# A change to a kernel

A Trainium2 kernel in raw Bass. Each change is traced through the code before it is run; then its result is given, and at the end why.

## The inputs

The reference program's inputs, by name, type and shape:

~~~text
x: float32 [32, 64, 256]
cond_1024: float32 [32, 256]
L0_cond_W: float32 [256, 512]
L0_cond_b: float32 [256]
L0_cond_alpha: float32 [256]
L0_ffn_W_A: float32 [8, 64, 256]
L0_ffn_W_B: float32 [8, 512, 64]
L0_ffn_W_up: float32 [8, 512, 256]
L0_ffn_W_down: float32 [8, 256, 512]
L1_cond_Wx: float32 [256, 256]
L1_cond_Wh: float32 [256, 256]
L1_cond_b: float32 [256]
L1_ffn_w1: float32 [1024, 256]
L1_ffn_w2: float32 [256, 1024]
~~~

## The kernel

This version passes the check below. Parts that the changes do not touch are left out, as marked.

~~~python
import numpy as np
import concourse.bass as bass
from concourse import mybir
from contextlib import ExitStack
F32 = mybir.dt.float32
F16 = mybir.dt.float16
I32 = mybir.dt.int32
ALU = mybir.AluOpType
ACT = mybir.ActivationFunctionType
AXX = mybir.AxisListType.X
P = 128
BATCH, STEPS, D = 32, 64, 256
KT = D // P
E, R, F = 8, 64, 512
FT = F // P
HID = 4 * D
HT = HID // P
NTOK = BATCH * STEPS
TILES = NTOK // P
SPT = P // BATCH
STILES = 2 * NTOK // P + E - 1
BIG = 3.0e38
EPS = 1e-5
ROUND = 1536.0
def live(t, count=TILES):
    return not isinstance(t, int) or 0 <= t < count
def later(n):
    return not isinstance(n, int) or n >= 1
def adaln_ffn(nc, x_fm, x_tm, h0_fm, w0, b0, alpha, wa, wb, wup, wdn, w1c, b1c, w1, w2, out):
    hs_dram = nc.dram_tensor("hs_rows", (NTOK, 2 * D), F16, kind="Internal").ap()
    y_dram = nc.dram_tensor("y_rows", (STILES * P, D), F32, kind="Internal").ap()
    ctx = ExitStack()
    with ctx:
        def sb(name, shape, dt=F32):
            return ctx.enter_context(nc.sbuf_tensor(name, shape, dt))
        def sem(name):
            return ctx.enter_context(nc.semaphore(name))
        ident = sb("ident", [P, P], F16)
        ones = sb("ones", [P, P], F16)
        before = sb("before", [P, P], F16)
# ... lines 41 to 47 left out
        z_hi = sb("z_hi", [P, KT, NTOK], F16)
# ... lines 49 to 56 left out
        stage = [sb(f"stage{i}", [P, 4096]) for i in range(2)]
        rows = stage[1][:, :].rearrange("p (t d) -> p t d", t=TILES)
        wa_s = sb("wa_s", [P, 2, KT, E, P], F16)
        wb_s = sb("wb_s", [P, E, F], F16)
        wup_s = sb("wup_s", [P, 2, KT, E, F], F16)
        wdn_s = sb("wdn_s", [P, 2, FT, E, D], F16)
# ... lines 63 to 85 left out
        both = sb("both", [P, E, TILES], F16)
# ... lines 87 to 99 left out
        slot_hi = sb("slot_hi", [P, 2, TILES])
        slot_lo = sb("slot_lo", [P, 2, TILES])
        le = sb("le", [P, STILES, E])
        tile_exp = sb("tile_exp", [P, STILES])
        tile_exp_i = sb("tile_exp_i", [P, STILES], I32)
        token_of = sb("token_of", [P, STILES], I32)
        root = sb("root", [P, 2, TILES])
        root_q = sb("root_q", [P, 2, TILES])
# ... lines 108 to 110 left out
        xs = [sb(f"xs{i}", [P, 2 * D], F16) for i in range(2)]
        xt = [sb(f"xt{i}", [P, 2, KT, P], F16) for i in range(2)]
        gh_s = sb("gh_s", [P, 2, P], F16)
        silu = sb("silu", [P, FT, P])
        act = sb("act", [P, FT, P])
        act_hi = [sb(f"act_hi{i}", [P, FT, P], F16) for i in range(2)]
        act_lo = [sb(f"act_lo{i}", [P, FT, P], F16) for i in range(2)]
        xa = sb("xa", [P, D])
        x1_s = sb("x1_s", [P, 2, D], F16)
        x1t = sb("x1t", [P, 2, KT, P], F16)
# ... lines 121 to 141 left out
        bank = [ctx.enter_context(nc.psum_tensor(f"bank{i}", [P, 512], F32)) for i in range(8)]
        def fm(b, n=KT):
            return bank[b][:, 0:n * P].rearrange("p (k t) -> p k t", k=n)
        def fm16(b, n):
            return bank[b][:, 0:n * P // 2].bitcast(F16).rearrange("p (k t) -> p k t", k=n)
        s_const = sem("s_const")
        s_in = sem("s_in")
        s_z = [sem(f"s_z{i}") for i in range(4)]
        s_rows = sem("s_rows")
        s_stage = [sem(f"s_stage{i}") for i in range(2)]
        s_free = sem("s_free")
        s_w0 = sem("s_w0")
        s_pool = sem("s_pool")
        s_zs = sem("s_zs")
# ... lines 156 to 185 left out
        xt_ready = sem("xt_ready")
        gh_mm = sem("gh_mm")
        gh_hi_r = sem("gh_hi_r")
        gh_lo_r = sem("gh_lo_r")
        g_mm = sem("g_mm")
        silu_r = sem("silu_r")
        act_r = sem("act_r")
        act_hi_r = sem("act_hi_r")
        act_lo_r = sem("act_lo_r")
        y_mm = sem("y_mm")
        y_out = sem("y_out")
        y_st = [sem(f"y_st{i}") for i in range(2)]
        s_wsum = sem("s_wsum")
# ... lines 199 to 228 left out
        waited = sem("waited")
        block = ctx.enter_context(nc.Block())
        UPE = E * F
        def staged():
            st = lambda c, n: stage[c % 2][:, 0:n]
            lst = []
            lst.append(("wa", [(stage[0][:, 0:KT * E * R].rearrange("p (k n) -> p k n", k=KT),
                                wa.rearrange("(k p) n -> p k n", p=P))]))
            lst.append(("wb", [(stage[1][0:R, :], wb), (stage[1][R:P, :], wb)]))
            for k in range(KT):
                lst.append(("up", [(st(k, UPE), wup[k * P:(k + 1) * P, :])]))
            for k in range(2):
                lst.append(("dn", [(st(k, 4096).rearrange("p (k n) -> p k n", k=2),
                                    wdn[2 * k * P:(2 * k + 2) * P, :].rearrange("(k p) n -> p k n", p=P))]))
            return lst
        @block.sync
        def _(sp):
            sp.dma_start(wrec[:, 0:2], w0.rearrange("m (k p) n -> p m k n", p=P)).then_inc(s_in, 16)
            for c in range(2):
                for r in (0, 32):
                    sp.dma_start(bias_f[r:r + 1, c, :], (b0, b1c)[c].rearrange("(a n) -> a n", a=1)).then_inc(s_in, 16)
            sp.dma_start(h0[:, :, :], h0_fm.rearrange("(k p) b -> p k b", p=P)).then_inc(s_in, 16)
            with nc.allow_non_contiguous_dma(reason="two numbers per partition"):
                sp.dma_start(leak_in[:, :], alpha.rearrange("(k p) -> p k", p=P)).then_inc(s_in, 16)
            zq = NTOK // 4
            for c in range(4):
                sp.dma_start(z[:, :, c * zq:(c + 1) * zq],
                             x_fm[:, c * zq:(c + 1) * zq].rearrange("(k p) t -> p k t", p=P)).then_inc(s_z[c], 16)
                if c == 0:
                    for dst, src in staged()[0][1]:
                        sp.dma_start(dst, src).then_inc(s_stage[0], 16)
                    for dst, src in staged()[1][1]:
                        sp.dma_start(dst, src).then_inc(s_stage[1], 16)
            sp.dma_start(wrec[:, 2:4], w1c.rearrange("m (k p) n -> p m k n", p=P)).then_inc(s_rows, 16)
            for n, (_, loads) in enumerate(staged()):
                if n >= 2:
                    sp.wait_ge(s_free, n - 1)
                    for dst, src in loads:
                        sp.dma_start(dst, src).then_inc(s_stage[n % 2], 16)
            def store_rows(tile, par):
                sp.wait_ge(rows_out, tile + 1)
                sp.dma_start(hs_dram[bass.ds(tile * P, P), :], hs_out[par][:, :]).then_inc(rows_st[par], 16)
            store_rows(0, 0)
            with sp.Fori(0, (TILES - 2) // 2) as i:
                store_rows(2 * i + 1, 1)
                store_rows(2 * i + 2, 0)
            store_rows(TILES - 1, 1)
            sp.wait_ge(s_wts, 1)
            sp.dma_start(stage[0][:, 0:KT * HID].rearrange("p (k n) -> p k n", k=KT),
                         w1.rearrange("(k p) n -> p k n", p=P)).then_inc(s_stage[0], 16)
            sp.dma_start(stage[0][:, KT * HID:2 * KT * HID].rearrange("p (k n) -> p k n", k=HT),
                         w2.rearrange("(k p) n -> p k n", p=P)).then_inc(s_stage[0], 16)
            sp.dma_start(rows, x_tm.rearrange("(t p) d -> p t d", p=P)).then_inc(s_rows, 16)
            def store_y(j, par):
                sp.wait_ge(y_out, j + 1)
                sp.dma_start(y_dram[bass.ds(j * P, P), :], y_sb[par][:, :]).then_inc(y_st[par], 16)
            with sp.Fori(0, STILES // 2) as i:
                store_y(2 * i, 0)
                store_y(2 * i + 1, 1)
            store_y(STILES - 1, 0)
            def store_out(tile, par):
                sp.wait_ge(out_ready, tile + 1)
                sp.dma_start(out[bass.ds(tile * P, P), :], out_sb[par][:, :]).then_inc(out_st[par], 16)
            with sp.Fori(0, TILES // 2) as i:
                store_out(2 * i, 0)
                store_out(2 * i + 1, 1)
            sp.wait_ge(out_st[0], 16 * TILES // 2)
            sp.wait_ge(out_st[1], 16 * TILES // 2)
        @block.gpsimd
        def _(pool):
            own = [0]
            def then_wait(ins):
                own[0] += 1
                ins.then_inc(s_pool, 1)
                pool.wait_ge(s_pool, own[0])
            zq = TILES // 4
            def split_z(tile):
                cols = slice(tile * P, (tile + 1) * P)
                then_wait(pool.tensor_copy(z_hi[:, :, cols], z[:, :, cols]))
                pool.tensor_tensor(z_lo[:, :, cols], z[:, :, cols], z_hi[:, :, cols], ALU.subtract).then_inc(s_zs, 1)
            pool.memset(ident[:, :], 0.0).then_inc(s_pool, 1)
            pool.memset(before[:, :], 1.0).then_inc(s_pool, 1)
            pool.memset(ones[:, :], 1.0)
# ... lines 312 to 319 left out
                    pool.wait_ge(s_z[0], 16)
                split_z(tile)
            def split(hi, lo, src):
                then_wait(pool.tensor_copy(hi, src))
                return pool.tensor_tensor(lo, src, hi, ALU.subtract)
            pool.wait_ge(s_stage[0], 16)
            src = stage[0][:, 0:KT * E * R].rearrange("p (k e r) -> p k e r", k=KT, e=E)
            for k in range(KT):
                then_wait(pool.tensor_copy(wa_s[:, 0, k, :, 0:R], src[:, k]))
                then_wait(pool.tensor_tensor(wa_s[:, 1, k, :, 0:R], src[:, k], wa_s[:, 0, k, :, 0:R], ALU.subtract))
            for k in range(KT):
                for part in range(2):
                    ins = pool.tensor_copy(wa_s[:, part, k, :, R:P], wa_s[:, part, k, :, 0:R])
            ins.then_inc(s_wa, 1)
            pool.wait_ge(s_wa, 1)
            pool.sem_inc(s_free, 1)
            for tile in range(2, TILES):
                if tile % zq == 0:
                    pool.wait_ge(s_z[tile // zq], 16)
                split_z(tile)
            pool.wait_ge(s_stage[1], 32)
            then_wait(pool.tensor_copy(wb_s[:, :, :], stage[1][:, :].rearrange("p (e f) -> p e f", e=E)))
            then_wait(pool.tensor_tensor(wb_s[R:P, :, :], stage[1][R:P, :].rearrange("p (e f) -> p e f", e=E),
                                         wb_s[R:P, :, :], ALU.subtract))
            pool.sem_inc(s_free, 1)
            for k in range(KT):
                pool.wait_ge(s_stage[k], 32 if k == 0 else 48)
                src = stage[k][:, 0:UPE].rearrange("p (e f) -> p e f", e=E)
                then_wait(split(wup_s[:, 0, k], wup_s[:, 1, k], src))
                pool.sem_inc(s_free, 1)
            for k in range(2):
                pool.wait_ge(s_stage[k], 48 if k == 0 else 64)
                src = stage[k][:, :].rearrange("p (k e f) -> p k e f", k=2, e=E)
                for t in range(2):
                    then_wait(split(wdn_s[:, 0, 2 * k + t], wdn_s[:, 1, 2 * k + t], src[:, t]))
            pool.sem_inc(s_wts, 1)
            pool.iota(iota_slot[:, :], pattern=[[1, P]], base=0, channel_multiplier=0,
# ... lines 357 to 411 left out
            def quantise_hidden(t, par):
                pool.wait_ge(qs_ready, t + 1)
                if live(t - 1):
                    pool.wait_ge(hqt_mm, t)
                pool.sem_inc(waited, 1)
                pool.tensor_scalar(hq[:, :], hid[par][:, :], quant2[par][:, :], ROUND, ALU.mult, ALU.add
                                   ).then_inc(hq_ready, 1)
            def tanh_tile(k, par):
                if live(k + 1):
                    split_x1(k + 1)
                if live(k + 2):
                    gather_y(k + 2, par)
                if live(k - 2):
                    quantise_hidden(k - 2, par)
# ... lines 426 to 436 left out
        def _(sc):
            sc.wait_ge(s_h0, 1)
            sc.activation(warm[:, 0:1], leak[:, 0, 0:1], ACT.Sigmoid)
            def square(k, half):
                if half == 0:
                    sc.wait_ge(gate_mm, k)
                    if live(k - 2):
                        sc.wait_ge(score_done, k - 1)
                cols = slice(half * 256, (half + 1) * 256)
                sc.activation(sq[:, cols], bank[2][:, cols], ACT.Square).then_inc(sq_done, 1)
            def gate_tile(k, par):
                for s in range(SPT):
# ... lines 449 to 452 left out
                    sc.wait_ge(v_ready, n + 1)
                    sc.activation(h_hi[par][:, :, cols], v[:, :, :], ACT.Tanh).then_inc(hi_ready, 1)
                    sc.activation(h32[:, :, :], v[:, :, :], ACT.Tanh).then_inc(h_ready, 1)
                    if live(k - 1) and s >= 2:
# ... lines 457 to 467 left out
            sc.activation(mixw[:, 0, :], diff[:, :], ACT.Sigmoid)
            sc.activation(mixw[:, 1, :], diff[:, :], ACT.Sigmoid, scale=-1.0).then_inc(s_mix, 1)
            sc.activation(warm[:, 1:2], leak[:, 0, 0:1], ACT.Silu)
            def y_tile(j, par):
                sc.wait_ge(y_mm, j + 1)
                if live(j - 2, STILES):
                    sc.wait_ge(y_st[par], 8 * (j - par))
                sc.activation(y_sb[par][:, :], bank[6][:, 0:D], ACT.Copy).then_inc(y_out, 1)
            def expert_tile(j, par):
                sc.wait_ge(gh_mm, j + 1)
                if live(j - 1, STILES):
                    sc.wait_ge(g_mm, j)
                sc.activation(gh_s[:, 0, :], bank[1][:, 0:P], ACT.Copy).then_inc(gh_hi_r, 1)
                sc.wait_ge(g_mm, j + 1)
                if live(j - 1, STILES):
                    sc.wait_ge(act_r, j)
                sc.activation(silu[:, :, :], fm(2 + par, FT), ACT.Silu).then_inc(silu_r, 1)
                sc.wait_ge(act_r, j + 1)
                if live(j - 2, STILES):
                    sc.wait_ge(y_mm, j - 1)
                sc.activation(act_hi[par][:, :, :], act[:, :, :], ACT.Copy).then_inc(act_hi_r, 1)
                if live(j - 1, STILES):
                    y_tile(j - 1, 1 - par)
            for j in range(3):
                expert_tile(j, j % 2)
            with sc.Fori(0, (STILES - 3) // 2) as i:
                expert_tile(2 * i + 3, 1)
                expert_tile(2 * i + 4, 0)
            y_tile(STILES - 1, 0)
            sc.activation(warm[:, 2:3], leak[:, 0, 0:1], ACT.Gelu)
            def gelu(t, par, half):
                if half == 0:
                    sc.wait_ge(up_mm, t + 1)
                    sc.wait_ge(gs_ready, t + 1)
                    if live(t - 2):
                        sc.wait_ge(hq_ready, t - 1)
                sc.activation(hid[par][:, half * 512:(half + 1) * 512], bank[4 + half][:, :], ACT.Gelu,
                              scale=deq1[:, bass.ds(t, 1)]).then_inc(gelu_done, 1)
            def copy_hqt(t, half):
                if half == 0:
                    sc.wait_ge(hqt_mm, t + 1)
                    if live(t - 1):
                        sc.wait_ge(down_mm, t)
                sc.activation(hqt[:, half * 4:(half + 1) * 4, :], fm16(7, HT)[:, half * 4:(half + 1) * 4, :],
                              ACT.Copy, bias=-ROUND).then_inc(hqt_ready, 1)
            def tanh_tile(k, par):
                for s in range(SPT):
# ... lines 515 to 534 left out
        def _(pe):
# ... lines 536 to 563 left out
            def z_project(t, par, ft):
                tc = bass.ds(t * P, P)
                if ft == 0:
                    pe.wait_ge(s_zs, t + 1)
                project(t, par, ft, 1, 0, lambda kt: z_hi[:, kt, tc], lambda kt: z_lo[:, kt, tc])
            def rows_of(t, par):
                if live(t - 1):
                    pe.wait_ge(rows_out, t)
                for part, h in enumerate((h_hi[par], h_lo[par])):
                    for kt in range(KT):
                        ins = nc.tensor.transpose(fm16(3, 4)[:, part * KT + kt, :], h[:, kt, :], ident[:, :])
                ins.then_inc(rows_t, 1)
# ... lines 576 to 618 left out
            mm(bank[4][:, 0:P], before[:, :], sel, start=True, stop=True)
            mm(bank[5][:, 0:P], ones[:, :], sel, start=True, stop=True).then_inc(s_rank, 1)
            for c in range(2):
                pe.wait_ge(s_oh, c + 1)
                for t in range(TILES):
                    ins = mm(bank[0][:, 0:STILES], oh[c][:, t, :], id_tile[:, c, t, :],
                             start=c == 0 and t == 0, stop=c == 1 and t == TILES - 1)
            ins.then_inc(s_inv, 1)
            def load_expert(j):
                return pe.value_load(tile_exp_i[0:1, bass.ds(j, 1)], min_val=0, max_val=E - 1)
            def transposed_h(j, par):
                pe.wait_ge(gathered[par], 8 * (j - par) + 16)
                if live(j - 1, STILES):
                    pe.wait_ge(xt_ready, j)
                for c in range(2 * KT):
                    ins = nc.tensor.transpose(fm16(0, 4)[:, c, :], xs[par][:, c * P:(c + 1) * P], ident[:, :])
                ins.then_inc(xt_mm, 1)
            def w_slice(w, part, kt, e, cols):
                return w[:, part, kt, bass.ds(e, 1), cols].rearrange("p a n -> p (a n)")
            def down(j, par):
                e = load_expert(j)
                pe.wait_ge(act_hi_r, j + 1)
                pe.wait_ge(act_lo_r, j + 1)
                if live(j - 1, STILES):
                    pe.wait_ge(y_out, j)
                todo = [(ft, a, b) for ft in range(FT) for a, b in ((0, 0), (0, 1), (1, 0))]
                for n, (ft, a, b) in enumerate(todo):
                    ins = mm(bank[6][:, 0:D], (act_hi, act_lo)[a][par][:, ft, :],
                             w_slice(wdn_s, b, ft, e, slice(0, D)), start=n == 0, stop=n == len(todo) - 1)
                ins.then_inc(y_mm, 1)
            def expert_tile(j, par):
                e = load_expert(j)
                pe.wait_ge(xt_ready, j + 1)
                if live(j - 1, STILES):
                    pe.wait_ge(gh_lo_r, j)
                todo = [(kt, a, b) for kt in range(KT) for a, b in ((0, 0), (0, 1), (1, 0))]
                for n, (kt, a, b) in enumerate(todo):
                    ins = mm(bank[1][:, 0:P], w_slice(wa_s, a, kt, e, slice(0, P)), xt[par][:, b, kt, :],
                             start=n == 0, stop=n == 5)
                ins.then_inc(gh_mm, 1)
                if live(j + 1, STILES):
                    transposed_h(j + 1, 1 - par)
                if live(j - 2, STILES):
                    pe.wait_ge(act_r, j - 1)
                for ft in range(FT):
                    for n, (kt, a, b) in enumerate(todo):
                        mm(fm(4 + par, FT)[:, ft, :], w_slice(wup_s, a, kt, e, slice(ft * P, (ft + 1) * P)),
                           xt[par][:, b, kt, :], start=n == 0, stop=n == 5)
                pe.wait_ge(gh_hi_r, j + 1)
                pe.wait_ge(gh_lo_r, j + 1)
                if live(j - 2, STILES):
                    pe.wait_ge(silu_r, j - 1)
                for ft in range(FT):
                    for part in range(2):
                        ins = mm(fm(2 + par, FT)[:, ft, :],
                                 wb_s[:, bass.ds(e, 1), ft * P:(ft + 1) * P].rearrange("p a n -> p (a n)"),
                                 gh_s[:, part, :], start=part == 0, stop=part == 1)
                ins.then_inc(g_mm, 1)
                if live(j - 1, STILES):
                    down(j - 1, 1 - par)
            pe.wait_ge(s_route, 1)
            pe.wait_ge(s_wts, 1)
            transposed_h(0, 0)
            for j in range(3):
                expert_tile(j, j % 2)
            with pe.Fori(0, (STILES - 5) // 2) as i:
                expert_tile(2 * i + 3, 1)
                expert_tile(2 * i + 4, 0)
            expert_tile(STILES - 2, 1)
            expert_tile(STILES - 1, 0)
            down(STILES - 1, 0)
            pe.wait_ge(s_wsum, 1)
            mm(bank[7][:, 0:2], onesf[:, :], wabs[:, :], start=True, stop=True).then_inc(s_wmean, 1)
            def x1_transposed(t):
                pe.wait_ge(x1_split, t + 1)
                if live(t - 1):
                    pe.wait_ge(x1t_ready, t)
                for c in range(2 * KT):
                    ins = nc.tensor.transpose(fm16(3, 4)[:, c, :],
                                              x1_s[:, c // KT, (c % KT) * P:(c % KT + 1) * P], ident[:, :])
                ins.then_inc(x1t_mm, 1)
            def x1_project(t, par, ft):
                if ft == 0:
                    pe.wait_ge(x1t_ready, t + 1)
                project(t, par, ft, 3, 1, lambda kt: x1t[:, 0, kt, :], lambda kt: x1t[:, 1, kt, :])
# ... lines 704 to 711 left out
            def xq_transposed(t):
                pe.wait_ge(xq_ready, t + 1)
                for kt in range(KT):
                    ins = nc.tensor.transpose(fm16(2, KT)[:, kt, :], xq[:, kt * P:(kt + 1) * P], ident[:, :])
                ins.then_inc(xqt_mm, 1)
# ... lines 717 to 725 left out
            def hq_transposed(t):
                pe.wait_ge(hq_ready, t + 1)
                if live(t - 1):
                    pe.wait_ge(hqt_ready, 2 * t)
                for c in range(HT):
                    ins = nc.tensor.transpose(fm16(7, HT)[:, c, :], hq[:, c * P:(c + 1) * P], ident[:, :])
                ins.then_inc(hqt_mm, 1)
            def down_quantised(t):
                pe.wait_ge(hqt_ready, 2 * t + 2)
                if live(t - 1):
                    pe.wait_ge(out_ready, t)
                for c in range(HT):
                    ins = mm(bank[6][:, 0:D], hqt[:, c, :], w2_q[:, c, :], start=c == 0, stop=c == HT - 1)
                ins.then_inc(down_mm, 1)
# ... lines 740 to 783 left out
        def _(dve):
            ve = nc.vector
            own = [0]
            def link(ins):
                own[0] += 1
                ins.then_inc(s_prep, 1)
                dve.wait_ge(s_prep, own[0])
            def by_token(x):
                return x.rearrange("p e t -> p t e")
            ve.memset(c127[:, :], 127.0)
            ve.memset(bias_s[:, :, :], 0.0)
            link(ve.memset(leak[:, :, :], 1.0))
            dve.wait_ge(s_in, 16 * 7)
            for m in range(2):
                link(ve.tensor_copy(wrec_hi[:, m], wrec[:, m]))
# ... lines 799 to 808 left out
            link(ins)
            ve.tensor_tensor(hl[:, :, :], h0[:, :, :], leak[:, :, :], ALU.mult).then_inc(hl_done, 1)
            dve.wait_ge(hl_done, 1)
            dve.sem_inc(s_h0, 1)
# ... lines 813 to 831 left out
            def copy_rows(t, par):
                dve.wait_ge(rows_t, t + 1)
                if live(t - 2):
                    dve.wait_ge(rows_st[par], 8 * (t - par))
                ve.tensor_copy(hs_out[par][:, :], bank[3][:, 0:D].bitcast(F16)).then_inc(rows_out, 1)
            def sum_squares(t):
                dve.wait_ge(sq_done, 2 * t + 2)
                ve.tensor_reduce(by_token(score[:, :, bass.ds(t, 1)]),
                                 sq[:, :].rearrange("p (a e r) -> p a e r", a=1, e=E), AXX, ALU.add
                                 ).then_inc(score_done, 1)
# ... lines 842 to 904 left out
                dve.wait_ge(s_oh, c + 1)
            link(ve.tensor_tensor(le[:, :, :], tile_end[:, :].unsqueeze(1).broadcast_to([P, STILES, E]),
                                  iota_tile_e[:, :, :], ALU.is_le))
            link(ve.tensor_reduce(tile_exp[:, :], le[:, :, :], AXX, ALU.add))
            link(ve.tensor_scalar(tile_exp_i[:, :], tile_exp[:, :], float(E - 1), None, ALU.min))
            dve.wait_ge(s_inv, 1)
            link(ve.tensor_copy(token_of[:, :], bank[0][:, 0:STILES]))
            dve.sem_inc(s_route, 1)
# ... lines 913 to 920 left out
            def copy_xt(j, par):
                dve.wait_ge(xt_mm, j + 1)
                if live(j - 2, STILES):
                    dve.wait_ge(g_mm, j - 1)
                ve.tensor_copy(xt[par][:, :, :, :].rearrange("p a k t -> p (a k t)"),
                               bank[0][:, 0:D].bitcast(F16)).then_inc(xt_ready, 1)
            def expert_tile(j, par):
                dve.wait_ge(gh_hi_r, j + 1)
                ve.tensor_tensor(gh_s[:, 1, :], bank[1][:, 0:P], gh_s[:, 0, :], ALU.subtract).then_inc(gh_lo_r, 1)
                if live(j + 1, STILES):
                    copy_xt(j + 1, 1 - par)
                dve.wait_ge(silu_r, j + 1)
                if live(j - 1, STILES):
                    dve.wait_ge(act_hi_r, j)
                    dve.wait_ge(act_lo_r, j)
                ve.tensor_tensor(act[:, :, :], silu[:, :, :], fm(4 + par, FT), ALU.mult).then_inc(act_r, 1)
                dve.wait_ge(act_hi_r, j + 1)
                ve.tensor_tensor(act_lo[par][:, :, :], act[:, :, :], act_hi[par][:, :, :],
                                 ALU.subtract).then_inc(act_lo_r, 1)
            copy_xt(0, 0)
            for j in range(3):
                expert_tile(j, j % 2)
            wst = [stage[0][:, c * KT * HID:(c + 1) * KT * HID] for c in range(2)]
            wq = [w1_q[:, :, :].rearrange("p k n -> p (k n)"), w2_q[:, :, :].rearrange("p k n -> p (k n)")]
            with dve.Fori(0, (STILES - 5) // 2) as i:
                expert_tile(2 * i + 3, 1)
                expert_tile(2 * i + 4, 0)
            dve.wait_ge(s_stage[0], 80)
            expert_tile(STILES - 2, 1)
            ve.tensor_reduce(wabs[:, 0:1], wst[0], AXX, ALU.add, apply_absolute_value=True)
            expert_tile(STILES - 1, 0)
            ve.tensor_reduce(wabs[:, 1:2], wst[1], AXX, ALU.add, apply_absolute_value=True).then_inc(s_wsum, 1)
            def combine(t, par):
                dve.wait_ge(c_gath[par], 16 * (t - par) + 32)
                row = rows[:, bass.ds(t, 1), :].rearrange("p a d -> p (a d)")
                ve.scalar_tensor_tensor(xa[:, :], ya[par][:, :], mixw[:, 0, bass.ds(t, 1)], row,
                                        ALU.mult, ALU.add).then_inc(c_xa, 1)
                dve.wait_ge(c_xa, t + 1)
                ve.scalar_tensor_tensor(row, yb[par][:, :], mixw[:, 1, bass.ds(t, 1)], xa[:, :],
                                        ALU.mult, ALU.add).then_inc(x1_ready, 1)
            def copy_x1t(t):
                dve.wait_ge(x1t_mm, t + 1)
                ve.tensor_copy(x1t[:, :, :, :].rearrange("p a k t -> p (a k t)"),
                               bank[3][:, 0:D].bitcast(F16)).then_inc(x1t_ready, 1)
            dve.wait_ge(s_wmean, 1)
            link(ve.tensor_scalar(wscale[:, :], bank[7][:, 0:2], 1.0 / (HID * D), EPS, ALU.mult, ALU.max))
# ... lines 967 to 996 left out
            def quantise_input(t):
                if live(t - 1):
                    dve.wait_ge(xqt_mm, t)
                ve.tensor_scalar(xq[:, :], bank[2][:, 0:D], peak[:, 3:4], ROUND, ALU.mult, ALU.add
                                 ).then_inc(xq_ready, 1)
            def copy_xqt(t):
                dve.wait_ge(xqt_mm, t + 1)
                if live(t - 1):
                    dve.wait_ge(up_mm, t)
                ve.tensor_scalar(xqt[:, :, :], fm16(2, KT), -ROUND, None, ALU.add).then_inc(xqt_ready, 1)
            def peak_hidden(t, par, half):
                dve.wait_ge(gelu_done, 2 * t + half + 1)
                ve.tensor_reduce(peak2[:, half:half + 1], hid[par][:, half * 512:(half + 1) * 512],
                                 AXX, ALU.max, apply_absolute_value=True).then_inc(hid_half, 1)
# ... lines 1011 to 1019 left out
            def write_out(t, par):
                dve.wait_ge(down_mm, t + 1)
                if live(t - 2):
                    dve.wait_ge(out_st[par], 8 * (t - par))
                ve.scalar_tensor_tensor(out_sb[par][:, :], bank[6][:, 0:D], deq2[:, bass.ds(t, 1)],
                                        rows[:, bass.ds(t, 1), :].rearrange("p a d -> p (a d)"),
                                        ALU.mult, ALU.add).then_inc(out_ready, 1)
# ... lines 1027 to 1063 left out
def kernel(x, cond_1024, L0_cond_W, L0_cond_b, L0_cond_alpha, L0_ffn_W_A, L0_ffn_W_B, L0_ffn_W_up,
# ... lines 1065 to 1087 left out
    args = [nc.dram_tensor(k, a.shape, F32, kind="ExternalInput").ap() for k, a in arrays.items()]
    out = nc.dram_tensor("out", (NTOK, D), F32, kind="ExternalOutput").ap()
# ... lines 1090 to 1093 left out
~~~

## The check

Each version is built for the chip and then run in the instruction-level simulator with its race detector on. The run must end, and the outputs must be finite and agree with the reference within bounds. A version can fail by a data race, a semaphore race, a deadlock, NaN or inf, wrong values, a read of memory that it has not written, or a refusal by the build. The simulator fills memory that was never written with NaN and refuses most reads of bytes that still belong to an earlier tile.

## Change 1, to the kernel above

~~~diff
--- before.py
+++ after.py
@@ -100,8 +100,9 @@
         slot_hi = sb("slot_hi", [P, 2, TILES])
         slot_lo = sb("slot_lo", [P, 2, TILES])
         le = sb("le", [P, STILES, E])
-        tile_exp = sb("tile_exp", [P, STILES])
-        tile_exp_i = sb("tile_exp_i", [P, STILES], I32)
+        near = sb("near", [P, STILES + 3])
+        word = sb("word", [P, STILES])
+        word_i = sb("word_i", [P, STILES], I32)
         token_of = sb("token_of", [P, STILES], I32)
         root = sb("root", [P, 2, TILES])
         root_q = sb("root_q", [P, 2, TILES])
@@ -111,10 +112,10 @@
         xs = [sb(f"xs{i}", [P, 2 * D], F16) for i in range(2)]
         xt = [sb(f"xt{i}", [P, 2, KT, P], F16) for i in range(2)]
         gh_s = sb("gh_s", [P, 2, P], F16)
-        silu = sb("silu", [P, FT, P])
-        act = sb("act", [P, FT, P])
-        act_hi = [sb(f"act_hi{i}", [P, FT, P], F16) for i in range(2)]
-        act_lo = [sb(f"act_lo{i}", [P, FT, P], F16) for i in range(2)]
+        silu = sb("silu", [P, F])
+        act = sb("act", [P, F])
+        act_s = sb("act_s", [P, 2, F], F16)
+        act_t = sb("act_t", [P, 2, FT, P], F16)
         xa = sb("xa", [P, D])
         x1_s = sb("x1_s", [P, 2, D], F16)
         x1t = sb("x1t", [P, 2, KT, P], F16)
@@ -149,7 +150,7 @@
         s_z = [sem(f"s_z{i}") for i in range(4)]
         s_rows = sem("s_rows")
         s_stage = [sem(f"s_stage{i}") for i in range(2)]
-        s_free = sem("s_free")
+        s_restage = [sem(f"s_restage{i}") for i in range(2)]
         s_w0 = sem("s_w0")
         s_pool = sem("s_pool")
         s_zs = sem("s_zs")
@@ -188,10 +189,14 @@
         gh_hi_r = sem("gh_hi_r")
         gh_lo_r = sem("gh_lo_r")
         g_mm = sem("g_mm")
+        u_mm = sem("u_mm")
         silu_r = sem("silu_r")
         act_r = sem("act_r")
         act_hi_r = sem("act_hi_r")
         act_lo_r = sem("act_lo_r")
+        at_mm = sem("at_mm")
+        at_hi_r = sem("at_hi_r")
+        at_lo_r = sem("at_lo_r")
         y_mm = sem("y_mm")
         y_out = sem("y_out")
         y_st = [sem(f"y_st{i}") for i in range(2)]
@@ -229,18 +234,11 @@
         waited = sem("waited")
         block = ctx.enter_context(nc.Block())
         UPE = E * F
-        def staged():
-            st = lambda c, n: stage[c % 2][:, 0:n]
-            lst = []
-            lst.append(("wa", [(stage[0][:, 0:KT * E * R].rearrange("p (k n) -> p k n", k=KT),
-                                wa.rearrange("(k p) n -> p k n", p=P))]))
-            lst.append(("wb", [(stage[1][0:R, :], wb), (stage[1][R:P, :], wb)]))
-            for k in range(KT):
-                lst.append(("up", [(st(k, UPE), wup[k * P:(k + 1) * P, :])]))
-            for k in range(2):
-                lst.append(("dn", [(st(k, 4096).rearrange("p (k n) -> p k n", k=2),
-                                    wdn[2 * k * P:(2 * k + 2) * P, :].rearrange("(k p) n -> p k n", p=P))]))
-            return lst
+        staged = [[(stage[0][:, 0:KT * E * R].rearrange("p (k n) -> p k n", k=KT), wa.rearrange("(k p) n -> p k n", p=P))],
+                  [(stage[1][0:R, :], wb), (stage[1][R:P, :], wb)]]
+        staged += [[(stage[k][:, 0:UPE], wup[k * P:(k + 1) * P, :])] for k in range(KT)]
+        staged += [[(stage[k][:, :].rearrange("p (k n) -> p k n", k=2),
+                     wdn[2 * k * P:(2 * k + 2) * P, :].rearrange("(k p) n -> p k n", p=P))] for k in range(2)]
         @block.sync
         def _(sp):
             sp.dma_start(wrec[:, 0:2], w0.rearrange("m (k p) n -> p m k n", p=P)).then_inc(s_in, 16)
@@ -255,16 +253,10 @@
                 sp.dma_start(z[:, :, c * zq:(c + 1) * zq],
                              x_fm[:, c * zq:(c + 1) * zq].rearrange("(k p) t -> p k t", p=P)).then_inc(s_z[c], 16)
                 if c == 0:
-                    for dst, src in staged()[0][1]:
-                        sp.dma_start(dst, src).then_inc(s_stage[0], 16)
-                    for dst, src in staged()[1][1]:
-                        sp.dma_start(dst, src).then_inc(s_stage[1], 16)
+                    for n in range(2):
+                        for dst, src in staged[n]:
+                            sp.dma_start(dst, src).then_inc(s_stage[n], 16)
             sp.dma_start(wrec[:, 2:4], w1c.rearrange("m (k p) n -> p m k n", p=P)).then_inc(s_rows, 16)
-            for n, (_, loads) in enumerate(staged()):
-                if n >= 2:
-                    sp.wait_ge(s_free, n - 1)
-                    for dst, src in loads:
-                        sp.dma_start(dst, src).then_inc(s_stage[n % 2], 16)
             def store_rows(tile, par):
                 sp.wait_ge(rows_out, tile + 1)
                 sp.dma_start(hs_dram[bass.ds(tile * P, P), :], hs_out[par][:, :]).then_inc(rows_st[par], 16)
@@ -302,9 +294,14 @@
                 ins.then_inc(s_pool, 1)
                 pool.wait_ge(s_pool, own[0])
             zq = TILES // 4
+            def high(hi, src):
+                return pool.tensor_scalar(hi, src, 1.0, 0.0, ALU.mult, ALU.add)
+            def load_staged(n):
+                for dst, src in staged[n]:
+                    pool.dma_start(dst, src).then_inc(s_restage[n % 2], 16)
             def split_z(tile):
                 cols = slice(tile * P, (tile + 1) * P)
-                then_wait(pool.tensor_copy(z_hi[:, :, cols], z[:, :, cols]))
+                then_wait(high(z_hi[:, :, cols], z[:, :, cols]))
                 pool.tensor_tensor(z_lo[:, :, cols], z[:, :, cols], z_hi[:, :, cols], ALU.subtract).then_inc(s_zs, 1)
             pool.memset(ident[:, :], 0.0).then_inc(s_pool, 1)
             pool.memset(before[:, :], 1.0).then_inc(s_pool, 1)
@@ -320,35 +317,35 @@
                     pool.wait_ge(s_z[0], 16)
                 split_z(tile)
             def split(hi, lo, src):
-                then_wait(pool.tensor_copy(hi, src))
+                then_wait(high(hi, src))
                 return pool.tensor_tensor(lo, src, hi, ALU.subtract)
             pool.wait_ge(s_stage[0], 16)
             src = stage[0][:, 0:KT * E * R].rearrange("p (k e r) -> p k e r", k=KT, e=E)
             for k in range(KT):
-                then_wait(pool.tensor_copy(wa_s[:, 0, k, :, 0:R], src[:, k]))
+                then_wait(high(wa_s[:, 0, k, :, 0:R], src[:, k]))
                 then_wait(pool.tensor_tensor(wa_s[:, 1, k, :, 0:R], src[:, k], wa_s[:, 0, k, :, 0:R], ALU.subtract))
             for k in range(KT):
                 for part in range(2):
-                    ins = pool.tensor_copy(wa_s[:, part, k, :, R:P], wa_s[:, part, k, :, 0:R])
+                    ins = high(wa_s[:, part, k, :, R:P], wa_s[:, part, k, :, 0:R])
             ins.then_inc(s_wa, 1)
             pool.wait_ge(s_wa, 1)
-            pool.sem_inc(s_free, 1)
+            load_staged(2)
             for tile in range(2, TILES):
                 if tile % zq == 0:
                     pool.wait_ge(s_z[tile // zq], 16)
                 split_z(tile)
             pool.wait_ge(s_stage[1], 32)
-            then_wait(pool.tensor_copy(wb_s[:, :, :], stage[1][:, :].rearrange("p (e f) -> p e f", e=E)))
+            then_wait(high(wb_s[:, :, :], stage[1][:, :].rearrange("p (e f) -> p e f", e=E)))
             then_wait(pool.tensor_tensor(wb_s[R:P, :, :], stage[1][R:P, :].rearrange("p (e f) -> p e f", e=E),
                                          wb_s[R:P, :, :], ALU.subtract))
-            pool.sem_inc(s_free, 1)
+            load_staged(3)
             for k in range(KT):
-                pool.wait_ge(s_stage[k], 32 if k == 0 else 48)
+                pool.wait_ge(s_restage[k], 16)
                 src = stage[k][:, 0:UPE].rearrange("p (e f) -> p e f", e=E)
                 then_wait(split(wup_s[:, 0, k], wup_s[:, 1, k], src))
-                pool.sem_inc(s_free, 1)
+                load_staged(4 + k)
             for k in range(2):
-                pool.wait_ge(s_stage[k], 48 if k == 0 else 64)
+                pool.wait_ge(s_restage[k], 32)
                 src = stage[k][:, :].rearrange("p (k e f) -> p k e f", k=2, e=E)
                 for t in range(2):
                     then_wait(split(wdn_s[:, 0, 2 * k + t], wdn_s[:, 1, 2 * k + t], src[:, t]))
@@ -468,32 +465,46 @@
             sc.activation(mixw[:, 0, :], diff[:, :], ACT.Sigmoid)
             sc.activation(mixw[:, 1, :], diff[:, :], ACT.Sigmoid, scale=-1.0).then_inc(s_mix, 1)
             sc.activation(warm[:, 1:2], leak[:, 0, 0:1], ACT.Silu)
-            def y_tile(j, par):
+            def copy_gh(j):
+                sc.wait_ge(gh_mm, j + 1)
+                if live(j - 1, STILES):
+                    sc.wait_ge(g_mm, j)
+                sc.activation(gh_s[:, 0, :], bank[1][:, 0:P], ACT.Copy).then_inc(gh_hi_r, 1)
+            def store_tile(j, par):
                 sc.wait_ge(y_mm, j + 1)
                 if live(j - 2, STILES):
                     sc.wait_ge(y_st[par], 8 * (j - par))
                 sc.activation(y_sb[par][:, :], bank[6][:, 0:D], ACT.Copy).then_inc(y_out, 1)
+            def copy_act_lo(j):
+                sc.wait_ge(at_mm, j + 1)
+                if live(j - 1, STILES):
+                    sc.wait_ge(y_mm, j)
+                sc.activation(act_t[:, 1, :, :], fm16(3, FT), ACT.Copy).then_inc(at_lo_r, 1)
             def expert_tile(j, par):
-                sc.wait_ge(gh_mm, j + 1)
-                if live(j - 1, STILES):
-                    sc.wait_ge(g_mm, j)
-                sc.activation(gh_s[:, 0, :], bank[1][:, 0:P], ACT.Copy).then_inc(gh_hi_r, 1)
-                sc.wait_ge(g_mm, j + 1)
-                if live(j - 1, STILES):
-                    sc.wait_ge(act_r, j)
-                sc.activation(silu[:, :, :], fm(2 + par, FT), ACT.Silu).then_inc(silu_r, 1)
-                sc.wait_ge(act_r, j + 1)
-                if live(j - 2, STILES):
-                    sc.wait_ge(y_mm, j - 1)
-                sc.activation(act_hi[par][:, :, :], act[:, :, :], ACT.Copy).then_inc(act_hi_r, 1)
-                if live(j - 1, STILES):
-                    y_tile(j - 1, 1 - par)
+                if live(j, STILES):
+                    sc.wait_ge(g_mm, j + 1)
+                    if live(j - 1, STILES):
+                        sc.wait_ge(act_r, j)
+                    sc.activation(silu[:, :], bank[2][:, :], ACT.Silu).then_inc(silu_r, 1)
+                if live(j - 1, STILES):
+                    copy_act_lo(j - 1)
+                if live(j + 1, STILES):
+                    copy_gh(j + 1)
+                if live(j, STILES):
+                    sc.wait_ge(act_r, j + 1)
+                    if live(j - 1, STILES):
+                        sc.wait_ge(at_mm, j)
+                    sc.activation(act_s[:, 0, :], act[:, :], ACT.Copy).then_inc(act_hi_r, 1)
+                if live(j - 1, STILES):
+                    store_tile(j - 1, 1 - par)
+            copy_gh(0)
             for j in range(3):
                 expert_tile(j, j % 2)
-            with sc.Fori(0, (STILES - 3) // 2) as i:
+            with sc.Fori(0, (STILES - 5) // 2) as i:
                 expert_tile(2 * i + 3, 1)
                 expert_tile(2 * i + 4, 0)
-            y_tile(STILES - 1, 0)
+            for j in range(STILES - 2, STILES + 1):
+                expert_tile(j, j % 2)
             sc.activation(warm[:, 2:3], leak[:, 0, 0:1], ACT.Gelu)
             def gelu(t, par, half):
                 if half == 0:
@@ -624,8 +635,12 @@
                     ins = mm(bank[0][:, 0:STILES], oh[c][:, t, :], id_tile[:, c, t, :],
                              start=c == 0 and t == 0, stop=c == 1 and t == TILES - 1)
             ins.then_inc(s_inv, 1)
-            def load_expert(j):
-                return pe.value_load(tile_exp_i[0:1, bass.ds(j, 1)], min_val=0, max_val=E - 1)
+            def load_experts(j):
+                packed = pe.value_load(word_i[0:1, bass.ds(j, 1)], min_val=0, max_val=E ** 4 - 1)
+                return [pe.snap((packed >> 3 * c) & (E - 1), min_val=0, max_val=E - 1) for c in range(4)]
+            parts = ((0, 0), (0, 1), (1, 0))
+            def w_slice(w, part, kt, e):
+                return w[:, part, kt, bass.ds(e, 1), :].rearrange("p a n -> p (a n)")
             def transposed_h(j, par):
                 pe.wait_ge(gathered[par], 8 * (j - par) + 16)
                 if live(j - 1, STILES):
@@ -633,60 +648,88 @@
                 for c in range(2 * KT):
                     ins = nc.tensor.transpose(fm16(0, 4)[:, c, :], xs[par][:, c * P:(c + 1) * P], ident[:, :])
                 ins.then_inc(xt_mm, 1)
-            def w_slice(w, part, kt, e, cols):
-                return w[:, part, kt, bass.ds(e, 1), cols].rearrange("p a n -> p (a n)")
-            def down(j, par):
-                e = load_expert(j)
+            def gate_hidden(j, par, e):
+                pe.wait_ge(xt_ready, j + 1)
+                if live(j - 1, STILES):
+                    pe.wait_ge(gh_lo_r, j)
+                for n, (kt, a, b) in enumerate((kt, a, b) for kt in range(KT) for a, b in parts):
+                    ins = mm(bank[1][:, 0:P], w_slice(wa_s, a, kt, e), xt[par][:, b, kt, :],
+                             start=n == 0, stop=n == 5)
+                ins.then_inc(gh_mm, 1)
+            def gate_product(j, e):
+                pe.wait_ge(gh_hi_r, j + 1)
+                pe.wait_ge(gh_lo_r, j + 1)
+                if live(j - 1, STILES):
+                    pe.wait_ge(silu_r, j)
+                for part in range(2):
+                    ins = mm(bank[2][:, :], gh_s[:, part, :],
+                             wb_s[:, bass.ds(e, 1), :].rearrange("p a n -> p (a n)"), start=part == 0, stop=part == 1)
+                ins.then_inc(g_mm, 1)
+            def up(j, par, kt, e):
+                if kt == 0:
+                    pe.wait_ge(xt_ready, j + 1)
+                    if live(j - 2, STILES):
+                        pe.wait_ge(act_r, j - 1)
+                for n, (a, b) in enumerate(parts):
+                    ins = mm(bank[4 + par][:, :], xt[par][:, b, kt, :], w_slice(wup_s, a, kt, e),
+                             start=kt == 0 and n == 0, stop=kt == KT - 1 and n == 2)
+                if kt == KT - 1:
+                    ins.then_inc(u_mm, 1)
+            def transposed_act(j):
                 pe.wait_ge(act_hi_r, j + 1)
                 pe.wait_ge(act_lo_r, j + 1)
                 if live(j - 1, STILES):
+                    pe.wait_ge(at_hi_r, j)
+                    pe.wait_ge(at_lo_r, j)
+                for part in range(2):
+                    for ft in range(FT):
+                        ins = nc.tensor.transpose(fm16((7, 3)[part], FT)[:, ft, :],
+                                                  act_s[:, part, ft * P:(ft + 1) * P], ident[:, :])
+                ins.then_inc(at_mm, 1)
+            def down(j, e):
+                pe.wait_ge(at_hi_r, j + 1)
+                pe.wait_ge(at_lo_r, j + 1)
+                if live(j - 1, STILES):
                     pe.wait_ge(y_out, j)
-                todo = [(ft, a, b) for ft in range(FT) for a, b in ((0, 0), (0, 1), (1, 0))]
+                todo = [(ft, a, b) for ft in range(FT) for a, b in parts]
                 for n, (ft, a, b) in enumerate(todo):
-                    ins = mm(bank[6][:, 0:D], (act_hi, act_lo)[a][par][:, ft, :],
-                             w_slice(wdn_s, b, ft, e, slice(0, D)), start=n == 0, stop=n == len(todo) - 1)
+                    ins = mm(bank[6][:, 0:D], act_t[:, a, ft, :], w_slice(wdn_s, b, ft, e),
+                             start=n == 0, stop=n == len(todo) - 1)
                 ins.then_inc(y_mm, 1)
-            def expert_tile(j, par):
-                e = load_expert(j)
-                pe.wait_ge(xt_ready, j + 1)
-                if live(j - 1, STILES):
-                    pe.wait_ge(gh_lo_r, j)
-                todo = [(kt, a, b) for kt in range(KT) for a, b in ((0, 0), (0, 1), (1, 0))]
-                for n, (kt, a, b) in enumerate(todo):
-                    ins = mm(bank[1][:, 0:P], w_slice(wa_s, a, kt, e, slice(0, P)), xt[par][:, b, kt, :],
-                             start=n == 0, stop=n == 5)
-                ins.then_inc(gh_mm, 1)
+            def expert_tile(j, par, experts):
+                e_last, e, e_next = experts
+                up(j, par, 0, e)
+                if live(j - 1, STILES):
+                    transposed_act(j - 1)
+                up(j, par, 1, e)
                 if live(j + 1, STILES):
-                    transposed_h(j + 1, 1 - par)
-                if live(j - 2, STILES):
-                    pe.wait_ge(act_r, j - 1)
-                for ft in range(FT):
-                    for n, (kt, a, b) in enumerate(todo):
-                        mm(fm(4 + par, FT)[:, ft, :], w_slice(wup_s, a, kt, e, slice(ft * P, (ft + 1) * P)),
-                           xt[par][:, b, kt, :], start=n == 0, stop=n == 5)
-                pe.wait_ge(gh_hi_r, j + 1)
-                pe.wait_ge(gh_lo_r, j + 1)
-                if live(j - 2, STILES):
-                    pe.wait_ge(silu_r, j - 1)
-                for ft in range(FT):
-                    for part in range(2):
-                        ins = mm(fm(2 + par, FT)[:, ft, :],
-                                 wb_s[:, bass.ds(e, 1), ft * P:(ft + 1) * P].rearrange("p a n -> p (a n)"),
-                                 gh_s[:, part, :], start=part == 0, stop=part == 1)
-                ins.then_inc(g_mm, 1)
-                if live(j - 1, STILES):
-                    down(j - 1, 1 - par)
+                    gate_hidden(j + 1, 1 - par, e_next)
+                if live(j + 2, STILES):
+                    transposed_h(j + 2, par)
+                if live(j - 1, STILES):
+                    down(j - 1, e_last)
+                if live(j + 1, STILES):
+                    gate_product(j + 1, e_next)
             pe.wait_ge(s_route, 1)
             pe.wait_ge(s_wts, 1)
             transposed_h(0, 0)
-            for j in range(3):
-                expert_tile(j, j % 2)
+            transposed_h(1, 1)
+            es = load_experts(0)
+            gate_hidden(0, 0, es[1])
+            gate_product(0, es[1])
+            expert_tile(0, 0, es[0:3])
+            es = load_experts(1)
+            expert_tile(1, 1, es[0:3])
+            expert_tile(2, 0, es[1:4])
             with pe.Fori(0, (STILES - 5) // 2) as i:
-                expert_tile(2 * i + 3, 1)
-                expert_tile(2 * i + 4, 0)
-            expert_tile(STILES - 2, 1)
-            expert_tile(STILES - 1, 0)
-            down(STILES - 1, 0)
+                es = load_experts(2 * i + 3)
+                expert_tile(2 * i + 3, 1, es[0:3])
+                expert_tile(2 * i + 4, 0, es[1:4])
+            es = load_experts(STILES - 2)
+            expert_tile(STILES - 2, 1, es[0:3])
+            expert_tile(STILES - 1, 0, es[1:4])
+            transposed_act(STILES - 1)
+            down(STILES - 1, es[2])
             pe.wait_ge(s_wsum, 1)
             mm(bank[7][:, 0:2], onesf[:, :], wabs[:, :], start=True, stop=True).then_inc(s_wmean, 1)
             def x1_transposed(t):
@@ -792,6 +835,7 @@
                 return x.rearrange("p e t -> p t e")
             ve.memset(c127[:, :], 127.0)
             ve.memset(bias_s[:, :, :], 0.0)
+            ve.memset(near[:, :], 0.0)
             link(ve.memset(leak[:, :, :], 1.0))
             dve.wait_ge(s_in, 16 * 7)
             for m in range(2):
@@ -905,8 +949,12 @@
                 dve.wait_ge(s_oh, c + 1)
             link(ve.tensor_tensor(le[:, :, :], tile_end[:, :].unsqueeze(1).broadcast_to([P, STILES, E]),
                                   iota_tile_e[:, :, :], ALU.is_le))
-            link(ve.tensor_reduce(tile_exp[:, :], le[:, :, :], AXX, ALU.add))
-            link(ve.tensor_scalar(tile_exp_i[:, :], tile_exp[:, :], float(E - 1), None, ALU.min))
+            link(ve.tensor_reduce(near[:, 1:STILES + 1], le[:, :, :], AXX, ALU.add))
+            link(ve.tensor_scalar(near[:, 1:STILES + 1], near[:, 1:STILES + 1], float(E - 1), None, ALU.min))
+            link(ve.scalar_tensor_tensor(word[:, :], near[:, 3:], float(E), near[:, 2:STILES + 2], ALU.mult, ALU.add))
+            link(ve.scalar_tensor_tensor(word[:, :], word[:, :], float(E), near[:, 1:STILES + 1], ALU.mult, ALU.add))
+            link(ve.scalar_tensor_tensor(word[:, :], word[:, :], float(E), near[:, 0:STILES], ALU.mult, ALU.add))
+            link(ve.tensor_copy(word_i[:, :], word[:, :]))
             dve.wait_ge(s_inv, 1)
             link(ve.tensor_copy(token_of[:, :], bank[0][:, 0:STILES]))
             dve.sem_inc(s_route, 1)
@@ -921,23 +969,37 @@
             def copy_xt(j, par):
                 dve.wait_ge(xt_mm, j + 1)
                 if live(j - 2, STILES):
-                    dve.wait_ge(g_mm, j - 1)
+                    dve.wait_ge(u_mm, j - 1)
                 ve.tensor_copy(xt[par][:, :, :, :].rearrange("p a k t -> p (a k t)"),
                                bank[0][:, 0:D].bitcast(F16)).then_inc(xt_ready, 1)
-            def expert_tile(j, par):
+            def copy_gh_lo(j):
                 dve.wait_ge(gh_hi_r, j + 1)
                 ve.tensor_tensor(gh_s[:, 1, :], bank[1][:, 0:P], gh_s[:, 0, :], ALU.subtract).then_inc(gh_lo_r, 1)
+            def copy_act_hi(j):
+                dve.wait_ge(at_mm, j + 1)
+                if live(j - 1, STILES):
+                    dve.wait_ge(y_mm, j)
+                ve.tensor_copy(act_t[:, 0, :, :], fm16(7, FT)).then_inc(at_hi_r, 1)
+            def expert_tile(j, par):
+                if live(j - 1, STILES):
+                    copy_act_hi(j - 1)
+                if live(j, STILES):
+                    dve.wait_ge(silu_r, j + 1)
+                    dve.wait_ge(u_mm, j + 1)
+                    if live(j - 1, STILES):
+                        dve.wait_ge(act_hi_r, j)
+                        dve.wait_ge(act_lo_r, j)
+                    ve.tensor_tensor(act[:, :], silu[:, :], bank[4 + par][:, :], ALU.mult).then_inc(act_r, 1)
                 if live(j + 1, STILES):
-                    copy_xt(j + 1, 1 - par)
-                dve.wait_ge(silu_r, j + 1)
-                if live(j - 1, STILES):
-                    dve.wait_ge(act_hi_r, j)
-                    dve.wait_ge(act_lo_r, j)
-                ve.tensor_tensor(act[:, :, :], silu[:, :, :], fm(4 + par, FT), ALU.mult).then_inc(act_r, 1)
-                dve.wait_ge(act_hi_r, j + 1)
-                ve.tensor_tensor(act_lo[par][:, :, :], act[:, :, :], act_hi[par][:, :, :],
-                                 ALU.subtract).then_inc(act_lo_r, 1)
+                    copy_gh_lo(j + 1)
+                if live(j, STILES):
+                    dve.wait_ge(act_hi_r, j + 1)
+                    ve.tensor_tensor(act_s[:, 1, :], act[:, :], act_s[:, 0, :], ALU.subtract).then_inc(act_lo_r, 1)
+                if live(j + 2, STILES):
+                    copy_xt(j + 2, par)
             copy_xt(0, 0)
+            copy_xt(1, 1)
+            copy_gh_lo(0)
             for j in range(3):
                 expert_tile(j, j % 2)
             wst = [stage[0][:, c * KT * HID:(c + 1) * KT * HID] for c in range(2)]
@@ -945,10 +1007,11 @@
             with dve.Fori(0, (STILES - 5) // 2) as i:
                 expert_tile(2 * i + 3, 1)
                 expert_tile(2 * i + 4, 0)
-            dve.wait_ge(s_stage[0], 80)
+            dve.wait_ge(s_stage[0], 48)
             expert_tile(STILES - 2, 1)
             ve.tensor_reduce(wabs[:, 0:1], wst[0], AXX, ALU.add, apply_absolute_value=True)
             expert_tile(STILES - 1, 0)
+            expert_tile(STILES, 1)
             ve.tensor_reduce(wabs[:, 1:2], wst[1], AXX, ALU.add, apply_absolute_value=True).then_inc(s_wsum, 1)
             def combine(t, par):
                 dve.wait_ge(c_gath[par], 16 * (t - par) + 32)
~~~

### Trace

1. The diff, in order.
- Buffers: `tile_exp`, `tile_exp_i` give way to `near` [P,42], `word`, `word_i` [P,39]. `silu`, `act` become [P,512]. `act_hi`/`act_lo` pairs become `act_s` [P,2,512] and `act_t` [P,2,4,128].
- Semaphores: `s_free` goes; `s_restage[2]`, `u_mm`, `at_mm`, `at_hi_r`, `at_lo_r` come.
- `staged` becomes a list; sync loads entries 0 and 1, and `load_staged` on Pool loads entries 2 to 5.
- Pool copies become `high` (times 1.0 plus 0.0).
- ScalarE: `copy_gh`, `store_tile`, `copy_act_lo`, new `expert_tile`, new loop bounds.
- PE: packed expert ids, `gate_hidden`, `gate_product`, `up`, `transposed_act`, `down`; banks 0 to 7 touched.
- VectorE: `near` memset, packing, `copy_gh_lo`, `copy_act_hi`, new order; `s_stage[0]` target 48.

2. Staging. Does Pool overwrite `stage` before its own reads end? `stage[0]` is read only by `then_wait` instructions before `load_staged(2)`. `stage[1]` likewise, after `wait_ge(s_stage[1], 32)`, before `load_staged(3)`. In the `wup` loop, k=0 waits 16, both halves of `split` are waited for, then entry 4 is loaded; k=1 does the same with entry 5. The targets of 32 come after the second load of each parity, which is issued only after 16 was seen, so no two transfers in flight share a semaphore. Closed.

3. Which increments remain on `s_stage`? On 0: `wa` 16, then after `s_wts` `w1` and `w2`, giving 48. VectorE waits 48, the total. On 1: two `wb` loads give 32. The sync writes to both stages follow `s_wts`, which follows the last waited `wdn` split. The removed `s_free` waits are replaced by Pool program position behind semaphore waits.

4. Are `high` and the Pool DMAs legal? All operands are SBUF, at most three dims; `tensor_scalar` on Pool is used in `quantise_hidden`. Multiplication by one and addition of zero give the same fp16 rounding as a copy. The DMAs are float32 to float32, so no cast is involved.

5. Packing. STILES = 32 + 7 = 39. `near[:, 1:40]` receives the 39 counts, capped at 7; `near[:, 3:]` is 42-3 = 39 wide, `near[:, 2:41]` 39, `near[:, 0:39]` 39. Columns 0, 40 and 41 come from the early memset, with many `link` waits before their reads. Word j holds e(j-1), e(j), e(j+1), e(j+2) from the low bits up. The largest is 4095, exact in fp32 and equal to `E ** 4 - 1`. Every packing instruction is linked, and `word_i` precedes `s_route`, on which PE waits before loading.

6. Expert indices. `load_experts(0)`: es[1]=e0, es[2]=e1. `load_experts(1)`: tile 1 takes e0,e1,e2 and tile 2 takes e1,e2,e3. Loop i=0: word 3, tiles 3 and 4; i=16: word 35, tiles 35 and 36. Word 37: tile 37 takes e36,e37,e38; tile 38 takes e37,e38 and an unused zero; `down(38, es[2])` takes e38. `packed >> 3 * c` parses as a shift by 3c. Whether the builder lowers shift and mask through `snap` is not shown; nothing printed contradicts it.

7. Shapes. `gate_product` has stationary `gh_s` [128,128 tokens] and moving `wb_s` [128,512]: output [tokens,512], one full bank. `up` likewise in bank 4+par, with `start` only at kt=0,n=0 and `stop` at kt=1,n=2. The transposes between the halves go to banks 7 and 3, so the zero region of bank 4+par is not touched. `transposed_act` turns [tokens,128] into [f,tokens]; `fm16(b,4)` is 512 fp16 in 1 KiB with unit-step pairs. `down` contracts f with `wdn_s` ft. All three hi/lo products are kept.

8. First trips. PE: `transposed_h(0)` needs gathered[0]=16; `transposed_h(1)` needs gathered[1]=16 and xt_ready 1; `gate_hidden(0)` gives gh_mm 1; `gate_product(0)` needs gh_hi_r 1 and gh_lo_r 1. ScalarE opens with `copy_gh(0)`; VectorE runs `copy_xt(0)`, `copy_xt(1)`, `copy_gh_lo(0)`. Tile 0 on PE: u_mm 1, gh_mm 2, xt_mm 3, then g_mm 2 after gh_lo_r 2 and silu_r 1. ScalarE gives silu_r 1, gh_hi_r 2, and after act_r 1 gives act_hi_r 1. VectorE needs silu_r 1 and u_mm 1, then gh_hi_r 2, then act_hi_r 1. Every wait is met.

9. Middle trip, j=10. Could PE and VectorE cross? PE `transposed_act(9)` needs act_lo_r 10 from VectorE tile 9. That tile needs gh_hi_r 11, i.e. gh_mm 11, issued in PE tile 9 before `down(8)`, and it needs xt_ready 11 from VectorE tile 8. PE tile 9 ends on gh_lo_r 11, which needs act_r 10, silu_r 10 and g_mm 10 from PE tile 8. `down(9)` needs y_out 9, stored by ScalarE tile 9 after y_mm 9 from PE tile 9. No cycle.

10. Reuse of single buffers.
- `act_s[0]`, tile j: ScalarE waits at_mm j, which implies PE has read it and act_lo_r j was reached. `act_s[1]`: VectorE waits act_hi_r j+1, behind at_mm j.
- `act_t`: both writers wait y_mm j.
- Banks 7 and 3: PE waits at_hi_r j and at_lo_r j.
- Bank 2, now single: `gate_product(j)` waits silu_r j. Bank 4+par: act_r j-1.
- `gh_s[1]`: gh_hi_r j+1 follows g_mm j in `copy_gh`.
- `xt[par]`: is u_mm j-1 enough where g_mm was used? PE issues `gate_hidden(j-2)` before `up(j-2)`, and the Trainium skill's tensor engine page says matmuls start and complete in program order, so u_mm covers both readers. Closed.

11. Newly used banks at phase change. Bank 7 and bank 3 are first written in `transposed_act(0)`, after act_hi_r 1 and act_lo_r 1, so earlier ScalarE and VectorE readers are finished. After the loop, PE waited at_lo_r 39 and at_hi_r 39, so `x1_transposed` on bank 3 and the mean on bank 7 are free of readers.

12. Last trips. ScalarE runs 0-2, 3-36 (17 trips), 37, 38, 39; trip 39 runs only `copy_act_lo(38)` and `store_tile(38, 0)`, waiting y_st[0] ≥ 304 = 19 stores (even tiles 0 to 36). VectorE's `expert_tile(STILES, 1)` runs only `copy_act_hi(38)`. `transposed_h(38)` falls in PE tile 36 and `copy_xt(38)` in VectorE tile 36. Totals: at_mm, y_mm and g_mm each reach 39; sync's 39 `store_y` match.

13. `gather_h` is left out; its guard on `xs` is unseen. PE now consumes gather j+2 during tile j, earlier than before, and the `gathered` targets are unchanged (j=2: 32), so the visible lines hold.

14. Space: the activation buffers total the same bytes and the packing adds about 170.

15. Weighing: no fault follows from a printed line. The riskiest new access is the overwrite of the now single `act_s`, closed by `sc.wait_ge(at_mm, j)` before the copy and by VectorE's wait on `act_hi_r`. Remaining doubt lies in the builder's shift-and-mask `snap` and the unseen `gather_h`. The forecast is a pass.

Verdict before the run: it passes the check (chance of passing: 85 in 100).

### Result

The version passed the check.

## Why change 1 passed

A near version failed with a data race:

~~~text
PsumBankConflict: PSUM bank conflict (core 0): Activation READ(bank7) and the earlier DVE READ(bank7) both use PSUM bank 7, partitions 0-31, and nothing orders them: the earlier instruction is DVE instruction #366 and engine Activation is only synchronized with DVE instructions through #364.
Prior Instruction I-4619 : DVE TensorCopy wait:S[at_mm]>=1 out=[dt.float16@act_t_set:[[1024, 128], [1, 512]]] in=[dt.float16@bank7_set:[[1024, 128], [1, 512]]]  update:S[at_hi_r]++1
[cut]
~~~

From that version to this one (the hunks that bear on the fault; 2 others are left out):

~~~diff
--- before.py
+++ after.py
@@ -480,5 +480,5 @@
                 if live(j - 1, STILES):
                     sc.wait_ge(y_mm, j)
-                sc.activation(act_t[:, 1, :, :], fm16(7, 2 * FT)[:, FT:, :], ACT.Copy).then_inc(at_lo_r, 1)
+                sc.activation(act_t[:, 1, :, :], fm16(3, FT), ACT.Copy).then_inc(at_lo_r, 1)
             def expert_tile(j, par):
                 if live(j, STILES):
@@ -486,5 +486,5 @@
                     if live(j - 1, STILES):
                         sc.wait_ge(act_r, j)
-                    sc.activation(silu[:, :], bank[2 + par][:, :], ACT.Silu).then_inc(silu_r, 1)
+                    sc.activation(silu[:, :], bank[2][:, :], ACT.Silu).then_inc(silu_r, 1)
                 if live(j - 1, STILES):
                     copy_act_lo(j - 1)
@@ -657,11 +657,11 @@
                              start=n == 0, stop=n == 5)
                 ins.then_inc(gh_mm, 1)
-            def gate_product(j, par, e):
+            def gate_product(j, e):
                 pe.wait_ge(gh_hi_r, j + 1)
                 pe.wait_ge(gh_lo_r, j + 1)
-                if live(j - 2, STILES):
-                    pe.wait_ge(silu_r, j - 1)
+                if live(j - 1, STILES):
+                    pe.wait_ge(silu_r, j)
                 for part in range(2):
-                    ins = mm(bank[2 + par][:, :], gh_s[:, part, :],
+                    ins = mm(bank[2][:, :], gh_s[:, part, :],
                              wb_s[:, bass.ds(e, 1), :].rearrange("p a n -> p (a n)"), start=part == 0, stop=part == 1)
                 ins.then_inc(g_mm, 1)
@@ -684,5 +684,5 @@
                 for part in range(2):
                     for ft in range(FT):
-                        ins = nc.tensor.transpose(fm16(7, 2 * FT)[:, part * FT + ft, :],
+                        ins = nc.tensor.transpose(fm16((7, 3)[part], FT)[:, ft, :],
                                                   act_s[:, part, ft * P:(ft + 1) * P], ident[:, :])
                 ins.then_inc(at_mm, 1)
@@ -980,5 +980,5 @@
                 if live(j - 1, STILES):
                     dve.wait_ge(y_mm, j)
-                ve.tensor_copy(act_t[:, 0, :, :], fm16(7, 2 * FT)[:, 0:FT, :]).then_inc(at_hi_r, 1)
+                ve.tensor_copy(act_t[:, 0, :, :], fm16(7, FT)).then_inc(at_hi_r, 1)
             def expert_tile(j, par):
                 if live(j - 1, STILES):
~~~

The easiest place to break is the evacuation of the transposed activations, where ScalarE and VectorE both start from `at_mm` with no order between them. The near version put both halves in bank 7. VectorE read `fm16(7, 2 * FT)[:, 0:FT, :]` and ScalarE read `fm16(7, 2 * FT)[:, FT:, :]`. The message names the VectorE TensorCopy waiting on `S[at_mm]>=1` and an Activation read of bank 7; the latter is likely the one in `copy_act_lo`.

The rule is in the message and in the Trainium skill's PSUM page: two engines on one bank and quadrant must be ordered, even for two reads of disjoint columns.

Here `fm16((7, 3)[part], FT)` sends the low half to bank 3. VectorE alone evacuates bank 7 and ScalarE alone evacuates bank 3 in this phase. PE rewrites either only after `pe.wait_ge(at_hi_r, j)` and `pe.wait_ge(at_lo_r, j)`.

Bank 3 had held the gate product of odd tiles, so that product moves wholly to `bank[2]`. There `pe.wait_ge(silu_r, j)` replaces the near version's `pe.wait_ge(silu_r, j - 1)`, because every tile now overwrites the same bank. The first transposes into bank 3 follow `act_lo_r` 1, which VectorE posts after its earlier `copy_rows` reads.

On a chip. No chip run of this version is shown, and a pass in the simulator leaves that open.

The trace in hindsight. The forecast was right. Steps 10 and 11 decided it: they order PE's writes to banks 2, 3 and 7 against the readers. The gap is that step 10 treats banks 7 and 3 only as PE write against reader. It never asks whether ScalarE and VectorE read one bank together, which is what failed in the near version, and step 15 names `act_s` as the riskiest access. Recounted and sound: 39 tiles, `near` 42 wide, 17 loop trips, 304 = 19 stores, and 168 bytes of growth. Step 6 left the shift, mask and `snap` to the builder; the pass settles that they build and give right indices. Step 13 rested on the left-out `gather_h`; the pass settles it for the simulator only.

To carry over. When two engines evacuate halves of one result on the same semaphore, check that the halves lie in different PSUM banks (or quadrants) or that the reads are ordered. If a bank is freed for this by merging a double buffer, check that its writer waits for the previous tile's reader.
